# A change to a kernel

A Trainium2 kernel in raw Bass. Each change is traced through the code before it is run; then its result is given, and at the end why.

## The inputs

From the reference program:

~~~python
kernel_name = 'mk_gnn_preln_d4_gnn_r8_d6eeb2'
~~~

The reference program's inputs, by name, type and shape:

~~~text
x: float32 [1250, 512]
src: int32 [21250]
dst: int32 [21250]
edge_attr_128: float32 [21250, 128]
edge_weight: float32 [21250]
edge_weight1: float32 [21250, 1]
L0_gnn_W_self: float32 [512, 512]
L0_gnn_W_neigh: float32 [512, 512]
L0_gnn_bias: float32 [512]
L0_gnn_gamma: float32 [512]
L0_gnn_beta: float32 [512]
L1_gnn_W1: float32 [512, 256]
L1_gnn_b1: float32 [256]
L1_gnn_W2: float32 [256, 512]
L1_gnn_b2: float32 [512]
L2_gnn_W1: float32 [512, 640]
L2_gnn_b1: float32 [512]
L2_gnn_W2: float32 [512, 512]
L2_gnn_b2: float32 [512]
L2_gnn_W_ih: float32 [1536, 512]
L2_gnn_W_hh: float32 [1536, 512]
L2_gnn_b_ih: float32 [1536]
L2_gnn_b_hh: float32 [1536]
L2_gnn_gamma: float32 [512]
L2_gnn_beta: float32 [512]
L2_gnn_run_mean: float32 [512]
L2_gnn_run_var: float32 [512]
L3_gnn_W: float32 [512, 512]
L3_gnn_b: float32 [512]
~~~

## The kernel

This version passes the check below. Parts that the changes do not touch are left out, as marked.

~~~python
from contextlib import ExitStack
import concourse.bass as bass
from concourse import mybir
ACT = mybir.ActivationFunctionType
ALU = mybir.AluOpType
AX = mybir.AxisListType
F32 = mybir.dt.float32
F32R = mybir.dt.float32r
BF16 = mybir.dt.bfloat16
I32 = mybir.dt.int32
N = 1250
E = 21250
D = 512
HID = 256
NB = 10
# ... lines 16 to 21 left out
LB = 125
LT = 18
# ... lines 24 to 27 left out
class Engine:
    def __init__(self, sem):
        self.sem, self.n, self.ops, self.seen = sem, 0, [], {}
    def wait(self, *after):
        for t in after:
            if t is None:
                continue
            if isinstance(t, list):
                self.wait(*t)
                continue
            sem, value = t
            if self.seen.get(sem.name, 0) < value:
                self.seen[sem.name] = value
                self.ops.append(lambda e, sem=sem, value=value: e.wait_ge(sem, value))
    def do(self, fn, *after):
        self.wait(*after)
        self.n += 1
        self.ops.append(lambda e: fn(e).then_inc(self.sem, 1))
        return (self.sem, self.n)
    def quiet(self, fn, *after):
        self.wait(*after)
        self.ops.append(fn)
    def last(self):
        return (self.sem, self.n)
    def flag(self, cell, *after):
        self.wait(*after)
        def fn(e):
            self.reg = e.alloc_register("flag_" + self.sem.name)
            e.reg_load(self.reg, cell)
        self.ops.append(fn)
    def note(self):
        self.n += 1
        self.ops.append(lambda e: e.sem_inc(self.sem, 1))
        return (self.sem, self.n)
# ... lines 62 to 69 left out
class Slot:
    def __init__(self, sem):
        self.sem, self.n = sem, 0
    def load(self, eng, out, in_, *after):
        eng.wait(*after)
        self.n += 16
        eng.ops.append(lambda e: e.dma_start(out, in_).then_inc(self.sem, 16))
        return (self.sem, self.n)
def rows(b):
    return 128 if b < NB - 1 else N - 128 * (NB - 1)
def got(e, sem, n):
    e.wait_ge(sem, n)
    e.sem_inc(sem, -n)
def chain_ops(e, sem, *fns):
    for fn in fns:
        fn(e).then_inc(sem, 1)
        got(e, sem, 1)
def weave(*gens):
    gens = list(gens)
    while gens:
        for g in list(gens):
            if next(g, gens) is gens:
                gens.remove(g)
def gnn(nc, io, out):
    ctx = ExitStack()
    sem = lambda name: ctx.enter_context(nc.semaphore(name))
    BASE = 16512
    def sb(name, shape, dt, off):
        return nc.alloc_sbuf_tensor_at(name, shape, dt, offset=BASE + off)
    slots = {}
    def slot(name):
        if name not in slots:
            slots[name] = Slot(sem("d_" + name))
        return slots[name]
    pe, act, dve, pool, sp = (Engine(sem(n)) for n in ("s_pe", "s_act", "s_dve", "s_pool", "s_sp"))
    off = 0
    def const(name, shape, dt):
        nonlocal off
# ... lines 108 to 126 left out
    P_WP = off
    WP = const("wp", [128, 6, 320], BF16)
    SIDX = const("sidx", [128, 180], I32)
    SDL = const("sdl", [128, 180], BF16)
# ... lines 131 to 154 left out
    P_X = 19552
    assert off <= P_X, off
    P_LO = P_X + 20480
    P_HI = P_LO + 51200
    P_Y = P_HI + 51200
    P_W = P_Y + 20480
    P_H = P_W + 23296
# ... lines 162 to 165 left out
    WSN = [[sb(f"wsn{m}{p}", [128, 4, D], F32R, P_LO + 8192 * (2 * m + p)) for p in range(2)] for m in range(2)]
    WRAW = [sb(f"wraw{m}", [128, 4, D], F32, P_LO + 32768 + 8192 * m) for m in range(2)]
    BROW = sb("brow", [128, D], F32, P_LO + 49152)
    AW = sb("AW", [128, NB, NB, 128], F32, P_LO)
# ... lines 170 to 177 left out
    LR = sb("LR", [128, NB, 2 * ROW], I32, P_W)
    LASTF = sb("lastf", [128, NB], F32, P_W + 1376)
    TH = sb("th", [128, NW + 10], F32, P_W + 1440)
    CMP = sb("cmp", [128, NB, NW + 10], BF16, P_W + 2752)
# ... lines 182 to 186 left out
    W1S = [sb(f"w1s{p}", [128, NB, 128], F32, P_W + 5120 * p) for p in range(2)]
    OH = [sb(f"oh{p}", [128, 128, 4], BF16, P_W + 10240 + 3264 * p) for p in range(4)]
    RR = [sb(f"rr{p}", [128, 40, 7, 4], BF16, P_W + 10240 + 3264 * p + 1024) for p in range(4)]
    H = [sb(f"h{p}", [128, D], F32, P_H + 2048 * p) for p in range(2)]
    HT = [[sb(f"ht{s}{p}", [128, 4, 128], F32R, P_H + 4096 + 4096 * s + 2048 * p) for p in range(2)] for s in range(2)]
    XR = [sb(f"xr{i}", [128, D], F32, P_T + 2048 * i) for i in range(3)]
    W1RAW = sb("w1raw", [128, 4, HID], F32, P_Y + 16384)
    W1P = [sb(f"w1p{p}", [128, 4, HID], F32R, P_W1 + 4096 * p) for p in range(2)]
    Y = [sb(f"y{p}", [128, NB, HID], F32R, P_Y + 10240 * p) for p in range(2)]
    AHI = sb("AHI", [128, NB, NB, 128], F32R, P_HI)
    ALO = sb("ALO", [128, NB, NB, 128], F32R, P_LO)
    X1S = [sb(f"x1s{p}", [128, NB, HID], F32R, P_W + 10240 * p) for p in range(2)]
    JUNK = sb("junk", [128, D], F32, P_W + 20480)
    T1 = [sb(f"t1{i}", [128, HID], F32, P_T + 1024 * i) for i in range(2)]
    XF = [sb(f"xf{i}", [128, HID], F32, P_T + 2048 + 1024 * i) for i in range(2)]
    B2R = sb("b2r", [128, D], F32, P_T + 4096)
    W2RAW = sb("w2raw", [128, 2, D], F32, P_H)
    W2P = [sb(f"w2p{p}", [128, 2, D], F32R, P_H + 4096 + 4096 * p) for p in range(2)]
    AG = [[sb(f"ag{s}{p}", [128, 2, D], F32R, P_Y + 8192 * s + 4096 * p) for p in range(2)] for s in range(2)]
    T2 = [GAM, BET]
    HTF = [sb("htf0", [128, NB, 4, 128], F32R, P_LO), sb("htf1", [128, NB, 4, 128], F32R, P_HI)]
    VARAW = sb("varaw", [128, 4, D], F32, P_W1)
    VBRAW = sb("vbraw", [128, D], F32, P_T + 2048)
    V1R = sb("v1r", [128, D], F32, P_T)
    VA = [sb(f"va{p}", [128, 4, D], F32R, P_LO + 20480 + 8192 * p) for p in range(2)]
    VB = [sb(f"vb{p}", [128, D], F32R, P_LO + 36864 + 2048 * p) for p in range(2)]
    PB = [sb(f"pb{i}", [128, D], F32, P_W + 2048 * i) for i in range(2)]
# ... lines 214 to 221 stand in the diff
    V2 = [sb(f"v2{p}", [128, 4, D], F32R, P_HI + 20480 + 8192 * p) for p in range(2)]
    TS = [sb(f"ts{i}", [128, D], F32, P_HI + 36864 + 2048 * i) for i in range(2)]
    TT = [sb(f"tt{p}", [128, 4, 256], F32R, P_HI + 40960 + 4096 * p) for p in range(2)]
    DKS = sb("dks", [65, 1280], F32, P_HI + 40960)
    B2S = sb("b2s", [65, D], F32, P_HI + 46080)
    AGT = [sb("agt0", [128, 4, 1280], F32R, P_Y), sb("agt1", [128, 4, 1280], F32R, P_X)]
    DK = sb("dk", [65, 1280], F32R, P_GAM)
    B2K = sb("b2k", [65, D], F32R, P_WP + 1536)
    IO_S = sb("io_s", [128, LB + 1, 6], BF16, P_WP)
    PVR = sb("pvr", [40, 128], F32, P_OC)
    PV = sb("pv", [128, 40], F32, P_OC + 640)
    PK = sb("pk", [128, 20], F32, P_OC + 800)
    GW_ = [[sb("gw00", [128, 2, 4, 384], F32R, P_LO + 32768), sb("gw01", [128, 2, 4, 384], F32R, P_W)],
           [sb("gw10", [128, 2, 4, 384], F32R, P_HI + 20480), sb("gw11", [128, 2, 4, 384], F32R, P_HI + 32768)]]
    X3 = sb("x3", [128, NB, D], F32, P_W + 12288)
    gb = [P_W1 + 2048 * i for i in range(4)] + [P_T + 2048 * i for i in range(3)] + [P_LO + 45056 + 2048 * i for i in range(3)]
    GB = [[sb(f"gb{i}{n}", [128, D], F32, gb[5 * i + n]) for n in range(5)] for i in range(2)]
    W3RAW = sb("w3raw", [128, 4, D], F32, P_LO + 20480)
    W3 = [sb("w30", [128, 4, D], F32R, P_LO + 32768), sb("w31", [128, 4, D], F32R, P_W)]
    G3 = [sb("g30", [128, NB, D], F32R, P_X), sb("g31", [128, NB, D], F32R, P_Y)]
    A1R = [sb(f"a1r{i}", [128, NB, 128], F32, P_LO + 5120 * i) for i in range(2)]
    A1 = [[sb(f"a1{i}0", [128, NB, 128], F32R, P_LO + 10240 + 5120 * i), sb(f"a1{i}1", [128, NB, 128], F32R, P_HI + 5120 * i)] for i in range(2)]
# ... lines 244 to 247 left out
    def bank(b, n=1):
        return PS[:, 512 * b:512 * (b + n)]
    imprecise = dict(allow_small_or_imprecise_dtypes=True)
    pool.do(lambda e: e.iota(TH[:, 0:NW], [[4, NW]], base=0, channel_multiplier=0, **imprecise))
    c_th = pool.do(lambda e: e.iota(TH[:, NW:], [[LB, 10]], base=0, channel_multiplier=0, **imprecise))
    for t in MV:
        pool.do(lambda e, t=t: e.memset(t[:, :, :], 1.0))
    for t in VC + VD:
        pool.do(lambda e, t=t: e.memset(t[:, :], 1.0))
    for t in (ONE_B, ONE_F, DR):
        pool.do(lambda e, t=t: e.memset(t[:, :], 1.0))
# ... lines 259 to 262 left out
    c_id = pool.do(lambda e: e.tensor_scalar(IDENT[:, :], IDI[:, :], 0.0, None, op0=ALU.is_equal), c_idi)
# ... lines 264 to 266 left out
    c_io = pool.do(lambda e: e.iota(TBASE[:, :], [[LB, 10], [0, LT]], base=62, channel_multiplier=0, **imprecise))
# ... lines 268 to 271 left out
    def load_x(eng, b):
        l_x[b] = slot(f"x{b}").load(eng, X[:rows(b), b, :], io["x"][128 * b:128 * b + rows(b), :])
    def load_w(eng, m, k):
        src = io["L0_wsT" if m == 0 else "L0_wnT"]
        l_w[m][k] = slot(f"w{m}{k}").load(eng, WRAW[m][:, k, :], src[128 * k:128 * (k + 1), :])
    load_x(sp, 0)
    l_lr = slot("lr").load(act, LR[:125, :, :], ei17.rearrange("(p i) c -> p i c", i=NB))
# ... lines 279 to 282 left out
    for b in range(2, NB):
        load_x(sp, b)
        if b == 2:
            l_br = slot("brow").load(sp, BROW[:, :], io["L0_bias"].partition_broadcast(128))
# ... lines 287 to 331 left out
    weave(ln0_stats((0,)), row_starts())
    t_cmp = t_cmp[0]
    t_h, t_tr, t_hth, t_htl, t_sg, t_s, t_gh, t_gl = ({} for _ in range(8))
    t_wh = [[None] * 4, [None] * 4]
    t_wl = [[None] * 4, [None] * 4]
    def wsplit(m, k):
        t_wh[m][k] = act.do(lambda e: e.activation(WSN[m][0][:, k, :], WRAW[m][:, k, :], ACT.Copy), l_w[m][k])
        t_wl[m][k] = dve.do(lambda e: e.tensor_tensor(WSN[m][1][:, k, :], WRAW[m][:, k, :], WSN[m][0][:, k, :].bitcast(F32), ALU.subtract), t_wh[m][k])
    def norm_relu(l, b, src, scale, *after):
        n = rows(b)
        h = (H3 if l == 4 else H)[b % 2]
        t_h[l, b] = act.do(lambda e: e.activation(h[:n, :], src, ACT.Relu, bias=NMR[l][:n, b:b + 1], scale=scale[:n, :]), *after)
    def trans(l, b, ps, *after):
        n = rows(b)
        h = (H3 if l == 4 else H)[b % 2]
        for k in range(4):
# ... lines 348 to 350 left out
            else:
                t_tr[l, b] = pe.do(fn)
    def ht_hi(l, b, ps, hi, *after):
        n = rows(b)
        src = ps.rearrange("p (k n) -> p k n", k=4)[:, :, :n]
        t_hth[l, b] = act.do(lambda e: e.activation(hi[:, :, :n], src, ACT.Copy), t_tr[l, b], *after)
    def ht_lo(l, b, ps, hi, lo, *after):
        n = rows(b)
        src = ps.rearrange("p (k n) -> p k n", k=4)[:, :, :n]
        t_htl[l, b] = dve.do(lambda e: e.tensor_tensor(lo[:, :, :n], src, hi[:, :, :n].bitcast(F32), ALU.subtract), t_hth[l, b], *after)
    def sg(b):
        n = rows(b)
        hi, lo = HT[b % 2]
        banks = (bank(2 + b % 2), bank(4 + b % 2))
        mm = [(m, w, k, p) for k in range(4) for p, w in ((0, 0), (0, 1), (1, 0)) for m in range(2)]
        for j, (m, w, k, p) in enumerate(mm):
            f = lambda e, m=m, w=w, k=k, p=p: e.matmul(banks[m][:n, :], HT[b % 2][p][:, k, :n], WSN[m][w][:, k, :],
                                                       start=(k == 0 and p == w == 0), stop=(k == 3 and p == 1))
            pe.wait((t_htl if p else t_hth)[0, b], (t_wl if w else t_wh)[m][k])
            if j == 0:
                pe.wait(t_s.get(b - 2), t_gh.get(b - 2), t_gl.get(b - 2))
# ... lines 372 to 375 left out
    def sg_evac(b):
        n = rows(b)
        s, g = bank(2 + b % 2), bank(4 + b % 2)
        t_gh[b] = act.do(lambda e: e.activation(G[0][:n, b, :], g[:n, :], ACT.Copy), t_sg[b])
        t_s[b] = dve.do(lambda e: e.tensor_tensor(X[:n, b, :], s[:n, :], BROW[:n, :], ALU.add), t_sg[b], l_br, t_h[0, b])
        t_gl[b] = dve.do(lambda e: e.tensor_tensor(G[1][:n, b, :], g[:n, :], G[0][:n, b, :].bitcast(F32), ALU.subtract), t_gh[b])
# ... lines 382 to 387 left out
        fn = lambda e, i=i: e.matmul(bank(6)[:1, 8:18], ONE_B[:125, :], CMP[:125, i, NW:], start=(i == 0), stop=(i == NB - 1))
# ... lines 389 to 394 left out
        dve.do(lambda e, j=j: e.tensor_scalar(IDX[:125, j, 0:2], bank(6)[:125, 0:2], float(N - TR), float(j), ALU.min, ALU.add), t_cnt)
# ... lines 396 to 400 left out
    for g in range(3):
        for t, src, lst, name in ((GI, ei17, l_gi, "gi"), (GF, ef17, l_gf, "gf")):
            s = slot(f"{name}{g}")
            pool.wait(t_idx)
            for j in range(TR):
                s.n += 16
                pool.ops.append(lambda e, g=g, j=j, t=t, src=src, s=s: e.indirect_dma_start(
                    t[:GN[g], g, j, :], None, src, bass.IndirectOffsetOnAxis(ap=IDX[:GN[g], j, g:g + 1], axis=0)).then_inc(s.sem, 16))
            lst[g] = (s.sem, s.n)
    sp.wait(t_offs)
    s_mi = slot("mi")
    for b in range(NB):
        h, r = divmod(b, 5)
        s_mi.n += 32
        def fn(e, b=b, h=h, r=r):
            v = e.value_load(OFFS[0:1, b:b + 1], min_val=0, max_val=E - LCAP)
            for a in range(2):
                e.dma_start(MI[LT * r:LT * (r + 1), h, a, :], io["sd"][a:a + 1, bass.ds(v, LCAP)].rearrange("a (j p) -> (a j) p", p=128)).then_inc(s_mi.sem, 16)
        sp.ops.append(fn)
    l_mi = (s_mi.sem, s_mi.n)
# ... lines 421 to 459 left out
        ps = bank(6 + g % 2)
# ... lines 461 to 470 left out
        ps = bank(6 + g % 2)
# ... lines 472 to 486 left out
    t_c2 = {}
# ... lines 488 to 498 left out
        ps = bank(7)
# ... lines 500 to 569 left out
    q_ld, q_oh, q_mm, q_ev, q_cs, q_sum, q_st, q_nx, q_v, q_dr, q_dt, q_ns, q_w, q_fx, q_gi, q_z, q_ts = (
        sem("q_" + n) for n in ("ld", "oh", "mm", "ev", "cs", "sum", "st", "nx", "v", "dr", "dt", "ns", "w", "fx", "gi", "z", "ts"))
# ... lines 572 to 579 left out
    SB = sb("sb", [128, 1], F32, P_LO + 11392)
# ... lines 581 to 591 left out
    def general1_sp(e):
        for m in range(3):
            with e.Fori(0, NB) as i:
                with e.Fori(0, SN) as t:
                    got(e, q_mm, 1)
                    for a in range(2):
                        e.dma_start(SDI[:, a, 0:1], io["sd"][a:a + 1, bass.ds(t * SE, SE)].rearrange("a (e o) -> (a e) o", o=1)).then_inc(q_ld, 16)
                    if m:
                        e.dma_start(SWT[:, 0:1], io["wf"][m - 1:m, bass.ds(t * SE, SE)].rearrange("a (e o) -> (a e) o", o=1)).then_inc(q_ld, 16)
# ... lines 601 to 605 left out
                if m == 0:
                    e.dma_start(nsd[bass.ds(i * 128, 128), :], SX[:, :]).then_inc(q_dr, 16)
                else:
                    e.dma_start(amat[m - 1, bass.ds(i * 128, 128), :], SA[:, :, :].rearrange("p q d -> p (q d)")).then_inc(q_dr, 16)
                if m < 2:
                    e.dma_start(degd[m:m + 1, bass.ds(i * 128, 128)], SROW[:, :]).then_inc(q_dr, 16)
# ... lines 612 to 624 left out
    def general1_dve(e):
# ... lines 626 to 628 left out
        for m in range(3):
            chain_ops(e, q_v, lambda e: e.memset(SB[:, :], 0.0))
            with e.Fori(0, NB):
                e.memset(SQ[:, :, :], 0.0).then_inc(q_oh, 1)
                with e.Fori(0, SN):
# ... lines 634 to 644 left out
                    e.tensor_tensor(SQ[:, :, :], SM[:, :].unsqueeze(2).to_broadcast([SE, NB, 128]),
                                    SR[:, :].unsqueeze(1).to_broadcast([SE, NB, 128]), ALU.mult).then_inc(q_oh, 1)
# ... lines 647 to 709 left out
    for b in range(NB):
# ... lines 711 to 713 left out
        if b + 1 < NB:
            hi, lo = HT[(b + 1) % 2]
# ... lines 716 to 759 left out
    def build(i, k):
        x, w0, nw = batch(i, k)
        o, r = OH[x % 4], RR[x % 4]
        ps = pair(x)[:, 512 * (x % 2):512 * (x % 2 + 1)]
        pe.wait(t_oh[x], t_ev.get(x - 4 + (x + 1) % 2))
        if x == 0:
            pe.wait(t_gh[9], t_gl[9], t_gh[8], t_gl[8])
        if x == 2:
            pe.wait(t_c2["flag"], t_codes[2], t_deg["l"])
# ... lines 769 to 783 left out
        for m, (dst, after) in enumerate(((C[i % 2][:, :, :], [t_prw.get(i - 2)]),
                                          (AW[:, i, :, :], [t_sg[NB - 1], t_s[NB - 1], t_ms9]),
                                          (W1S[i % 2][:, :, :], [l_st.get(i - 2), t_cmp, t_cnt]))):
# ... lines 787 to 796 left out
    def selfloop(i):
        n = rows(i)
        pool.wait(t_all[i])
# ... lines 800 to 806 left out
    def product(i, part):
        n = rows(i)
        ps = bank(2 + i % 2)
        mm = [(q, p) for q in range(NB) for p in range(2)]
        for j in range((0, 7, 14)[part], (7, 14, 20)[part]):
# ... lines 812 to 814 left out
            if j == 0:
                pe.wait(t_all[i], t_s[8], t_s[9], t_gh[9], t_gl[9], t_pr.get(i - 2))
# ... lines 817 to 849 left out
    def y_prod(j):
        n = rows(j)
        ps = bank(1)[:n, 0:HID]
        hi, lo = HT[j % 2]
        mm = [(k, a, w) for k in range(4) for a, w in ((0, 0), (0, 1), (1, 0))]
        for x, (k, a, w) in enumerate(mm):
            fn = lambda e, k=k, a=a, w=w, x=x: e.matmul(ps, HT[j % 2][a][:, k, :n], W1P[w][:, k, :], start=(x == 0), stop=(x == 11))
            pe.wait((t_htl if a else t_hth)[2, j], t_w1)
            if x == 0:
                pe.wait(t_yh.get(j - 1), t_yl.get(j - 1))
# ... lines 860 to 939 left out
    t_p1, t_xf, t_xh, t_xl, t_p2, t_agh, t_agl, t_w2, t_t2, t_ss, t_x2, t_hadd, t_p, t_pb = ({} for _ in range(14))
# ... lines 941 to 945 left out
    def prod1(d):
        n = rows(d)
        ps = bank(2 + d % 2)[:n, 0:HID]
        mm = [(q, a, w) for q in range(NB) for a, w in ((0, 0), (0, 1), (1, 0))]
        for x, (q, a, w) in enumerate(mm):
            kk = rows(q)
            fn = lambda e, q=q, a=a, w=w, kk=kk, x=x: e.matmul(ps, (AHI, ALO)[a][:kk, d, q, :n], Y[w][:kk, q, :], start=(x == 0), stop=(x == len(mm) - 1))
            if x == 0:
                pe.wait(t_ah[d], t_al[d], t_yh[9], t_yl[9], t_yh[8], t_yl[8], t_pr[8], t_pr[9], t_xf.get(d - 2))
# ... lines 955 to 969 left out
    for d in range(NB):
# ... lines 971 to 975 left out
        weave(*work)
        work = []
    weave(conv1(NB - 1))
    l_v1 = slot("v1r").load(sp, V1R[:, :], io["L2_b1"].partition_broadcast(128), t_xl[9], t_xl[8])
    l_vb = slot("vbraw").load(sp, VBRAW[:, :], io["L2_W1T"][D:D + 128, :], t_xl[9], t_xl[8])
    CH = [(0, 4), (4, 4), (8, 2)]
    def prod2(c):
        b0, nb = CH[c]
        for f in range(2):
            ps = bank(4 + 2 * (c % 2) + f)[:, 0:128 * nb]
            mm = [(q, a, w) for q in range(NB) for a, w in ((0, 0), (1, 0), (0, 1))]
            for x, (q, a, w) in enumerate(mm):
# ... lines 988 to 990 left out
                if x == 0:
                    pe.wait(t_xl[9], t_agl.get((c - 2, f)), t_ev[max(t_ev)])
                if x < len(mm) - 1:
                    pe.quiet(fn)
                else:
                    t_p2[c, f] = pe.do(fn)
    def prod2_evac(c):
        b0, nb = CH[c]
        for f in range(2):
            ps = bank(4 + 2 * (c % 2) + f)[:, 0:128 * nb]
            hi, lo = AG[c % 2]
            t_agh[c, f] = act.do(lambda e, f=f, ps=ps: e.activation(hi[:, f, 0:128 * nb], ps, ACT.Copy), t_p2[c, f], t_p1[9], t_w2.get(3) if c == 2 else None)
            t_agl[c, f] = dve.do(lambda e, f=f, ps=ps: e.tensor_tensor(lo[:, f, 0:128 * nb], ps, hi[:, f, 0:128 * nb].bitcast(F32), ALU.subtract), t_agh[c, f])
            yield
    def w2prod(b):
        n = rows(b)
        c = b // 4
        ps = bank(2 + b % 2)[:n, :]
        j = 128 * (b % 4)
        mm = [(f, a, w) for f in range(2) for a, w in ((0, 0), (0, 1), (1, 0))]
        for x, (f, a, w) in enumerate(mm):
            fn = lambda e, f=f, a=a, w=w, x=x: e.matmul(ps, AG[c % 2][a][:, f, j:j + n], W2P[w][:, f, :], start=(x == 0), stop=(x == 5))
            pe.wait(t_agh[c, f], t_agl[c, f], t_w2p)
            if x == 0:
                pe.wait(t_t2.get(b - 2), t_xf[9], t_xf[8])
            if x < 5:
                pe.quiet(fn)
            else:
                t_w2[b] = pe.do(fn)
    def conv2(b):
        n = rows(b)
        t_t2[b] = dve.do(lambda e: e.scalar_tensor_tensor(T2[b % 2][:n, :], bank(2 + b % 2)[:n, :], DINV[:n, b:b + 1], B2R[:n, :], ALU.mult, ALU.add),
                         t_w2[b], l_b2, t_x2.get(b - 2), t_ss.get(b - 2), t_x1[9], t_xb[9])
# ... lines 1024 to 1045 left out
    pd = nc.dram_tensor("p_scratch", [N, D], F32).ap()
    xhd = nc.dram_tensor("xh_scratch", [N, D], F32).ap()
    l_pd, l_xh = {}, {}
    def add_h(b):
        n = rows(b)
        t_hadd[b] = pool.do(lambda e: e.tensor_tensor(X[:n, b, :], X[:n, b, :], H[b % 2][:n, :], ALU.add), t_h[3, b], t_x2[b])
        l_xh[b] = slot("xh").load(sp, xhd[128 * b:128 * b + n, :], X[:n, b, :], t_hadd[b])
    def p_prod(b):
        n = rows(b)
        ps = bank(6 + b % 2)[:n, :]
        mm = [(k, a, w) for k in range(4) for a, w in ((0, 0), (0, 1), (1, 0))]
        for x, (k, a, w) in enumerate(mm):
            fn = lambda e, k=k, a=a, w=w, x=x: e.matmul(ps, HTF[a][:, b, k, :n], VA[w][:, k, :], start=(x == 0), stop=(x == 11))
            pe.wait((t_htl if a else t_hth)[3, b], t_va[w][k])
            if x == 0:
                pe.wait(t_pb.get(b - 2), t_agl[1, 0], t_agl[1, 1])
            if x < 11:
                pe.quiet(fn)
            else:
                t_p[b] = pe.do(fn)
    def p_evac(b):
        n = rows(b)
        t_pb[b] = dve.do(lambda e: e.tensor_tensor(PB[b % 2][:n, :], bank(6 + b % 2)[:n, :], V1R[:n, :], ALU.add), t_p[b], l_v1, l_pd.get(b - 2), t_p2[2, 0], t_p2[2, 1])
        yield
        l_pd[b] = slot(f"pd{b % 2}").load(sp, pd[128 * b:128 * b + n, :], PB[b % 2][:n, :], t_pb[b])
    prod2(0)
    weave(prod2_evac(0))
# ... lines 1073 to 1075 left out
    for k in range(4):
        t_va[0].append(act.do(lambda e, k=k: e.activation(VA[0][:, k, :], VARAW[:, k, :], ACT.Copy), l_va, t_p2[1, 0], t_p2[1, 1]))
        t_va[1].append(pool.do(lambda e, k=k: e.tensor_tensor(VA[1][:, k, :], VARAW[:, k, :], VA[0][:, k, :].bitcast(F32), ALU.subtract), t_va[0][k]))
    t_vb.append(act.do(lambda e: e.activation(VB[0][:, :], VBRAW[:, :], ACT.Copy), l_vb, t_p2[1, 0], t_p2[1, 1]))
    t_vb.append(pool.do(lambda e: e.tensor_tensor(VB[1][:, :], VBRAW[:, :], VB[0][:, :].bitcast(F32), ALU.subtract), t_vb[0]))
    for p in range(2):
        t_pad = pool.do(lambda e, p=p: e.memset(HTF[p][:, NB - 1, :, N - 1152:].bitcast(F32), 0.0), t_p2[0, 0], t_p2[0, 1])
    weave(prod2_evac(1))
    for st in range(NB + 5):
        if st < NB:
            w2prod(st)
            weave(conv2(st))
        if st == 3:
            prod2(2)
            weave(prod2_evac(2))
        b = st - 3
        if 0 <= b < NB:
            norm_relu(3, b, X[:rows(b), b, :], YD[b + 1][:, 1:2], t_ln[3][b], t_x2[b], t_tr.get((3, b - 2)), t_hadd.get(b - 2), t_w2p)
            add_h(b)
            trans(3, b, bank(b % 2), t_hth.get((3, b - 2)), t_htl.get((3, b - 2)))
            ht_hi(3, b, bank(b % 2), HTF[0][:, b], t_p2[0, 0], t_p2[0, 1], t_p2[1, 1] if b > 3 else None, t_p2.get((2, 1)) if b > 7 else None)
# ... lines 1097 to 1102 left out
        if 0 <= st - 1 < NB:
            work = [chain2(st - 1, st - 2), seq(*other)]
            weave(*work)
            weave(l1_add(st - 1))
        elif 0 <= st - 2 < NB:
            weave(chain2(st - 1, st - 2), seq(*other))
        else:
            weave(seq(*other))
    t_io = pool.do(lambda e: e.iota(IO_S[:, :, :], [[1, LB + 1], [0, 6]], base=-62, channel_multiplier=0, **imprecise), t_build[max(t_build)], t_oh[max(t_oh)])
    for p, t in ((0, t_p2[2, 1]), (1, t_hadd[9])):
        t_apad = pool.do(lambda e, p=p: e.memset(AGT[p][:, :, N:].bitcast(F32), 0.0), t, t_w2[9], (slot("xh").sem, slot("xh").n))
    l_v2 = slot("v2raw").load(sp, V2RAW[:, :, :], io["L2_W2T"].rearrange("(k p) o -> p k o", p=128), t_va)
    t_v2 = [[], []]
    for k in range(4):
        t_v2[0].append(act.do(lambda e, k=k: e.activation(V2[0][:, k, :], V2RAW[:, k, :], ACT.Copy), l_v2, t_p2[2, 1]))
        t_v2[1].append(pool.do(lambda e, k=k: e.tensor_tensor(V2[1][:, k, :], V2RAW[:, k, :], V2[0][:, k, :].bitcast(F32), ALU.subtract), t_v2[0][k]))
    t_k = [pool.do(lambda e: e.memset(DKS[:, :], 0.0), t_p2[2, 1]), pool.do(lambda e: e.memset(B2S[:, :], 0.0))]
    t_k = [pool.do(lambda e: e.memset(DK[:, :].bitcast(F32), 0.0), t_x2[9], t_xf[9]),
           pool.do(lambda e: e.memset(B2K[:, :].bitcast(F32), 0.0), t_oh[max(t_oh)])]
    for r in (0, 32, 64):
        l_k = [slot("dks").load(sp, DKS[r:r + 1, :N], degd[0:1, 0:N], t_k),
               slot("b2s").load(sp, B2S[r:r + 1, :], io["L2_b2"].rearrange("(a n) -> a n", a=1), t_k)]
    for r in (0, 32, 64):
        t_k = [act.do(lambda e, r=r: e.activation(DK[r:r + 1, :], DKS[r:r + 1, :], ACT.Copy), l_k),
               act.do(lambda e, r=r: e.activation(B2K[r:r + 1, :], B2S[r:r + 1, :], ACT.Copy), l_k)]
    t_k = t_k + [dve.do(lambda e: e.tensor_tensor(DK[64:65, :], DKS[64:65, :], DK[64:65, :].bitcast(F32), ALU.subtract), t_k),
                 dve.do(lambda e: e.tensor_tensor(B2K[32:33, :], B2S[32:33, :], B2K[32:33, :].bitcast(F32), ALU.subtract), t_k)]
    for p in range(2):
        t_tpad = pool.do(lambda e, p=p: e.memset(TT[p][:, :, 2 * LB:].bitcast(F32), 0.0), t_k)
    r0 = 0
    for name, n in (("L2_b_ih", 12), ("L2_b_hh", 12), ("L2_gamma", 4), ("L2_beta", 4), ("L2_run_mean", 4), ("L2_run_var", 4)):
        l_pv = slot("pvr").load(sp, PVR[r0:r0 + n, :], io[name].rearrange("(m p) -> m p", p=128), t_build[max(t_build)])
        r0 += n
    NU = NB * LT // 2
    UB = LT // 2
    t_ea, t_eal, t_z, t_zp, t_zh, t_zl, t_sc, t_s2, t_ts, t_tt, t_tth, t_ttl, t_ag, t_agth, t_agtl = ({} for _ in range(15))
    l_ea, l_zp = {}, {}
# ... lines 1140 to 1146 stand in the diff
            if i:
                v = v + 128 * i
            e.dma_start(EAR[c % 3][:, :, :].rearrange("p t n -> p (t n)"), io["eaT"][:, bass.ds(v, 768)]).then_inc(s.sem, 16)
        sp.ops.append(fn)
        l_ea[c] = (s.sem, s.n)
    def ea_split(u):
# ... lines 1153 to 1170 stand in the diff
    def z_prod(u):
        for h in range(2):
            ps = bank(2 * (u % 2) + h)
            for x, (a, w) in enumerate(((0, 0), (0, 1), (1, 0))):
                fn = lambda e, a=a, w=w, x=x, h=h, ps=ps: e.matmul(ps, EA[u % 4][a][:, h, :], VB[w][:, :], start=(x == 0), stop=(x == 2))
                pe.wait((t_eal if a else t_ea)[u], t_vb, t_zp.get(u - 2), t_hth[3, 8], t_htl[3, 8], t_hth[3, 9], t_htl[3, 9], t_t2[8], t_t2[9])
                if (h, x) == (1, 2):
                    t_z[u] = pe.do(fn)
# ... lines 1179 to 1210 stand in the diff
        ps = bank(4 + b % 2)
        for k in range(4):
            fn = lambda e, k=k: e.transpose(ps[:, 128 * k:128 * k + LB], TS[b % 2][:LB, 128 * k:128 * (k + 1)], IDENT[:LB, :LB])
            if k < 3:
                pe.quiet(fn, t_ts[b], l_tf[b])
            else:
                t_tt[b] = pe.do(fn)
    def tt_hi(b):
        hi = TT[0][:, :, LB * (b % 2):LB * (b % 2 + 1)]
        t_tth[b] = act.do(lambda e: e.activation(hi, tview(b), ACT.Copy), t_tt[b], t_ag.get(b // 2 - 1), t_tpad)
    def tt_lo(b):
        hi, lo = (TT[p][:, :, LB * (b % 2):LB * (b % 2 + 1)] for p in range(2))
        t_ttl[b] = dve.do(lambda e: e.tensor_tensor(lo, tview(b), hi.bitcast(F32), ALU.subtract), t_tth[b], t_ag.get(b // 2 - 1))
        yield
    def agg(j, m):
        ps = bank(6 + m // 2)[:, 256 * (m % 2):256 * (m % 2 + 1)]
        pe.quiet(lambda e: e.matmul(ps, B2K[:, 128 * m:128 * (m + 1)], DK[:, 2 * LB * j:2 * LB * j + 256], start=True, stop=False),
                 t_k, t_agth.get(j - 1), t_agtl.get(j - 1), t_pb[8], t_pb[9])
        mm = [(k, a, w) for k in range(4) for a, w in ((0, 0), (1, 0), (0, 1))]
        for x, (k, a, w) in enumerate(mm):
            fn = lambda e, k=k, a=a, w=w, x=x: e.matmul(ps, V2[w][:, k, 128 * m:128 * (m + 1)], TT[a][:, k, :], start=False, stop=(x == 11))
            pe.wait(*((t_ttl if a else t_tth)[2 * j + i] for i in range(2)), t_v2)
            if (m, x) == (3, 11):
                t_ag[j] = pe.do(fn)
            else:
                pe.quiet(fn)
    def agg_hi(j):
        src = bank(6, 2).rearrange("p (m n) -> p m n", m=4)[:, :, :2 * LB]
        dst = AGT[0][:, :, 2 * LB * j:2 * LB * (j + 1)]
        t_agth[j] = act.do(lambda e: e.activation(dst, src, ACT.Copy), t_ag[j], t_w2[9], t_apad)
    def agg_lo(j):
        src = bank(6, 2).rearrange("p (m n) -> p m n", m=4)[:, :, :2 * LB]
        dst, hi = (AGT[p][:, :, 2 * LB * j:2 * LB * (j + 1)] for p in (1, 0))
        t_agtl[j] = dve.do(lambda e: e.tensor_tensor(dst, src, hi.bitcast(F32), ALU.subtract), t_agth[j], t_apad)
        yield
    t_gate, t_gwh, t_gwl = {}, {}, {}
    l_gw = {}
    def load_gw(m):
        out, src = GRAW[:, :, :, :].rearrange("p a k n -> p (a k) n"), io["L2_Wg"][m].rearrange("p a k n -> p (a k) n")
        for a, b, after in ((0, 8, t_z.get(NU - 1)),) if m == 0 else ((0, 8, t_gwl[m - 1]),):
            l_gw[m] = slot(f"graw{a}").load(sp, out[:, a:b, :], src[:, a:b, :], after)
# ... lines 1252 to 1255 left out
    UO = sb("uo", [SE, 5, LB], F32, P_H + 3072)
    UT = sb("ut", [LB, D], F32, P_H + 6144)
    def general2_sp(e):
        for g in range(2):
            with e.Fori(0, SN) as t:
                got(e, q_mm, 1)
                for a in range(2):
                    e.dma_start(UI[:, a:a + 1], io["sd"][a:a + 1, bass.ds(t * SE, SE)].rearrange("a (e o) -> (a e) o", o=1)).then_inc(q_ld, 16)
                e.dma_start(UE[:, :], io["eaT"][:, bass.ds(t * SE, SE)]).then_inc(q_ld, 16)
# ... lines 1265 to 1274 left out
    def general2_pool(e):
        for g in range(2):
            with e.Fori(0, SN):
                got(e, q_ld, 48)
                e.indirect_dma_start(UP[:, :], None, pd, bass.IndirectOffsetOnAxis(ap=UI[:, 0:1], axis=0)).then_inc(q_gi, 16)
        got(e, q_w, 1)
    def general2_pe(e):
        def spread(start, stop):
            got(e, q_oh, 1)
            for j in range(5):
                t = e.matmul(bank(j)[:LB, :], UO[:, j, :], UP[:, :], start=start, stop=stop)
# ... lines 1286 to 1296 left out
    def general2_dve(e):
        for ticket in [t_hth[3, 9], t_htl[3, 9], t_pb[9], t_pb[8], t_t2[8], t_t2[9], l_pd[8], l_pd[9], t_io, t_h[3, 9], t_tr[3, 9], t_hadd[8], t_hadd[9], *t_vb]:
            e.wait_ge(*ticket)
        chain_ops(e, q_v, lambda e: e.memset(SDL[:, :], 2000.0), lambda e: e.memset(UP[:, :], 0.0))
        for g in range(2):
            e.memset(UO[:, :, :], 0.0).then_inc(q_oh, 1)
            with e.Fori(0, SN):
                got(e, q_z, 1)
                chain_ops(
                    e, q_v,
                    lambda e: e.tensor_tensor(UP[:, :], bank(5)[:SE, :], UP[:, :], ALU.add),
                    lambda e: e.tensor_scalar(UP[:, :], UP[:, :], 0.0, None, ALU.max),
                    lambda e: e.tensor_scalar(UF[:, 0:1], UI[:, 1:2], float(62 + 5 * LB * g), None, ALU.subtract),
                    *(lambda e, j=j: e.tensor_scalar(UO[:, j, :], IO_S[:SE, :LB, 0], float(LB * j), UF[:, 0:1], ALU.add, ALU.is_equal) for j in range(4)))
                e.tensor_scalar(UO[:, 4, :], IO_S[:SE, :LB, 0], float(4 * LB), UF[:, 0:1], ALU.add, ALU.is_equal).then_inc(q_oh, 1)
            got(e, q_ev, 1)
            e.memset(UO[:, :, :], 0.0).then_inc(q_oh, 1)
            for j in range(5):
                got(e, q_ev, 1)
                chain_ops(e, q_v, lambda e: e.tensor_copy(UT[:, :], bank(j)[:LB, :]))
                e.sem_inc(q_st, 1)
            got(e, q_nx, 1)
        e.sem_inc(q_w, 3)
    for eng, part in ((sp, general2_sp), (pool, general2_pool), (pe, general2_pe), (dve, general2_dve)):
        eng.branch(part)
    l_tf = {}
    def fix_t(b):
        sp.wait(t_ts[b])
        def fix(e):
            e.dma_start(TS[b % 2][:LB, :], tsd[b]).then_inc(q_ts, 16)
# ... lines 1327 to 1381 stand in the diff
    t = dve.do(lambda e: e.tensor_scalar(PK[:, 16:20], PV[:, 36:40], 1e-5, None, ALU.add), t_pv)
    res = []
    weave(rsqrt(PK[:, 16:20], PK[:, 8:12], 4, [t], res))
    t = dve.do(lambda e: e.tensor_tensor(PK[:, 8:12], PK[:, 8:12], PV[:, 24:28], ALU.mult), res[0])
    t = dve.do(lambda e: e.tensor_tensor(PK[:, 12:16], PK[:, 8:12], PV[:, 32:36], ALU.mult), t)
    t_pk = dve.do(lambda e: e.tensor_tensor(PK[:, 12:16], PV[:, 28:32], PK[:, 12:16], ALU.subtract), t)
    t_gr, t_gz, t_tn, t_gn, t_hh, t_gd, t_gt, t_x3 = ({} for _ in range(8))
    l_x3 = {}
    for b in range(NB):
        l_x3[b] = slot("x3").load(sp, X3[:rows(b), b, :], xhd[128 * b:128 * b + rows(b), :], t_z[NU - 1], t_zl[NU - 1], t_sc[NU - 1], (slot("xh").sem, slot("xh").n))
    l_x3 = l_x3[NB - 1]
    def gw_split(m):
        hi, lo = GW_[m % 2]
        t_gwh[m] = []
        for a in range(2):
            t_gwh[m].append(act.do(lambda e, a=a: e.activation(hi[:, a, :, :], GRAW[:, a, :, :], ACT.Copy), l_gw[m], t_gate.get((m - 2, 2, 3)), t_z[NU - 1], t_sc[NU - 1], t_ag[NB // 2 - 1] if m else None))
        ts = []
        for a in range(2):
            ts.append(pool.do(lambda e, a=a: e.tensor_tensor(lo[:, a, :, :], GRAW[:, a, :, :], hi[:, a, :, :].bitcast(F32), ALU.subtract), t_gwh[m][a]))
        t_gwl[m] = ts
    def gates(m, c):
# ... lines 1403 to 1405 left out
        hi, lo = GW_[m % 2]
        w2 = (hi, lo)
        for x, (g, mats) in enumerate(((0, (1, 0)), (2, (1,)), (2, (0,)), (1, (1, 0)))):
            ps = bank(4 * i + x)[:, :n]
            mm = [(mat, k, a, w) for mat in mats for k in range(4) for a, w in ((0, 0), (1, 0), (0, 1))]
            for y, (mat, k, a, w) in enumerate(mm):
# ... lines 1412 to 1414 left out
                if y == 0:
                    pe.wait(t_gwh[m], t_gwl[m], t_agth[NB // 2 - 1], t_agtl[NB // 2 - 1], t_pad, t_apad, free_gate(m, c, x))
# ... lines 1417 to 1420 left out
    def prev(m, c, d):
        x = 3 * m + c - d
        return divmod(x, 3) if x >= 0 else None
    def free_gate(m, c, x):
        q = prev(m, c, 2)
        if q is None:
            return [t_zp[NU - 1], t_zp[NU - 2], t_tth[NB - 1], t_ttl[NB - 1], t_tth[NB - 2], t_ttl[NB - 2], t_pv, t_agth[NB // 2 - 1], t_agtl[NB // 2 - 1]]
        return [t_x3[q]] if x == 0 else [t_tn[q]] if x in (1, 2) else [t_gz[q]]
    def gru(m, c):
# ... lines 1430 to 1434 left out
        after = [t_gd[q], t_gt[q]] if q else [t_sc[NU - 1], t_z[NU - 1], t_v2]
# ... lines 1436 to 1443 left out
        t = dve.do(lambda e: e.tensor_tensor(DD, HH, T, ALU.subtract), t_gn[m, c], t_hh[m, c], after)
# ... lines 1445 to 1455 left out
        ps = bank(4 * i)
# ... lines 1457 to 1471 left out
    for s3 in range(13):
        m, c = divmod(s3, 3)
        if s3 < 12:
# ... lines 1475 to 1479 left out
            weave(gru(m, c))
        if s3 >= 1:
            weave(gru_out(*divmod(s3 - 1, 3)))
    l_w3 = slot("w3raw").load(sp, W3RAW[:, :, :], io["L3_WT"].rearrange("(k p) o -> p k o", p=128), t_gwh[3], t_gwl[3])
    l_b3 = slot("b3r").load(sp, B3R[:, :], io["L3_b"].partition_broadcast(128), t_gt[3, 2], t_gt[3, 1], t_gd[3, 2])
    t_w3 = [[], []]
    for k in range(4):
        t_w3[0].append(act.do(lambda e, k=k: e.activation(W3[0][:, k, :], W3RAW[:, k, :], ACT.Copy), l_w3, t_gate[2, 2, 3]))
        t_w3[1].append(pool.do(lambda e, k=k: e.tensor_tensor(W3[1][:, k, :], W3RAW[:, k, :], W3[0][:, k, :].bitcast(F32), ALU.subtract), t_w3[0][k]))
    t_g3, t_g3h, t_g3l, t_a1h, t_a1l, t_o, t_xo = ({} for _ in range(7))
    l_a1, l_out = {}, {}
    def load_a1(b):
        l_a1[b] = slot(f"a1r{b % 2}").load(sp, A1R[b % 2][:, :, :rows(b)], aw1d[b].rearrange("p (q d) -> p q d", q=NB)[:, :, :rows(b)],
                                           t_a1h.get(b - 2), t_a1l.get(b - 2), l_st[8], l_st[9], t_gate[3, 2, 3])
    def a1_split(b):
        n = rows(b)
        t_a1h[b] = act.do(lambda e: e.activation(A1[b % 2][0][:, :, :n], A1R[b % 2][:, :, :n], ACT.Copy), l_a1[b], t_o.get(b - 2), t_gate[3, 2, 3])
        t_a1l[b] = pool.do(lambda e: e.tensor_tensor(A1[b % 2][1][:, :, :n], A1R[b % 2][:, :, :n], A1[b % 2][0][:, :, :n].bitcast(F32), ALU.subtract), t_a1h[b], t_o.get(b - 2), t_hh[3, 2])
# ... lines 1498 to 1507 left out
    def g3_prod(b):
        n = rows(b)
        ps = bank(2 + b % 2)[:n, :]
        mm = [(k, a, w) for k in range(4) for a, w in ((0, 0), (0, 1), (1, 0))]
        for x, (k, a, w) in enumerate(mm):
            fn = lambda e, k=k, a=a, w=w, x=x: e.matmul(ps, HT3[b % 2][a][:, k, :n], W3[w][:, k, :], start=(x == 0), stop=(x == 11))
            pe.wait((t_htl if a else t_hth)[4, b], t_w3[w][k])
            if x == 0:
                pe.wait(t_g3h.get(b - 2), t_g3l.get(b - 2))
# ... lines 1517 to 1520 left out
    def g3_hi(b):
        n = rows(b)
        t_g3h[b] = act.do(lambda e: e.activation(G3[0][:n, b, :], bank(2 + b % 2)[:n, :], ACT.Copy), t_g3[b], t_gate[3, 2, 3])
    def g3_lo(b):
        n = rows(b)
        t_g3l[b] = dve.do(lambda e: e.tensor_tensor(G3[1][:n, b, :], bank(2 + b % 2)[:n, :], G3[0][:n, b, :].bitcast(F32), ALU.subtract), t_g3h[b])
        yield
    def o_prod(b):
        n = rows(b)
        ps = bank(4 + b % 2)[:n, :]
        mm = [(q, a, w) for q in range(NB) for a, w in ((0, 0), (0, 1), (1, 0))]
        for x, (q, a, w) in enumerate(mm):
            kk = rows(q)
            fn = lambda e, q=q, a=a, w=w, kk=kk, x=x: e.matmul(ps, A1[b % 2][a][:kk, q, :n], G3[w][:kk, q, :], start=(x == 0), stop=(x == len(mm) - 1))
            if x == 0:
                pe.wait(t_a1h[b], t_a1l[b], t_g3h[9], t_g3l[9], t_xo.get(b - 2))
# ... lines 1537 to 1540 left out
    def out_add(b):
# ... lines 1542 to 1544 left out
        l_out[b] = slot(f"out{b % 2}").load(sp, out[128 * b:128 * b + n, :], X3[:n, b, :], t_xo[b])
    t_xb3 = {}
    for c, (b0, nb) in enumerate(CH):
        for b in range(b0, b0 + nb):
            weave(lnstat(4, b, X3[:rows(b), b, :], t_x3[3, c]))
# ... lines 1550 to 1553 left out
    for b in range(NB + 1):
        if b < NB:
# ... lines 1556 to 1559 left out
            hi, lo = HT3[b % 2]
# ... lines 1561 to 1572 left out
    sp.wait(*l_out.values())
# ... lines 1574 to 1615 left out
~~~

## The check

Each version is built for the chip and then run in the instruction-level simulator with its race detector on. The run must end, and the outputs must be finite and agree with the reference within bounds. A version can fail by a data race, a semaphore race, a deadlock, NaN or inf, wrong values, a read of memory that it has not written, or a refusal by the build. The simulator fills memory that was never written with NaN and refuses most reads of bytes that still belong to an earlier tile.

## Change 1, to the kernel above

~~~diff
--- before.py
+++ after.py
@@ -214,8 +214,8 @@
     GRAW = sb("graw", [128, 2, 4, 384], F32, P_LO + 20480)
     EAR = [sb(f"ear{i}", [128, 6, 128], F32, P_LO + 40960 + 3072 * i) for i in range(3)]
     EA = [[sb(f"ea{i}{p}", [128, 2, 128], F32R, P_LO + 20480 + 1024 * (2 * i + p)) for p in range(2)] for i in range(4)]
-    SH = [sb(f"sh{i}", [128, LB + 1, 6], F32R, P_W + 3072 * i) for i in range(2)]
-    ZP = [sb(f"zp{i}", [128, 2, D], F32, P_W + 6144 + 4096 * i) for i in range(5)]
+    SH = [sb(f"sh{i}", [128, LB + 1, 6], F32R, (P_W, P_W + 3072, P_LO + 28672)[i]) for i in range(3)]
+    ZP = [sb(f"zp{i}", [128, 2, D], F32, P_W + (6144 + 4096 * i if i < 5 else 43008)) for i in range(6)]
     ZSH = [sb(f"zsh{i}", [128, 2, D], F32R, P_W + 26624 + 4096 * i) for i in range(3)]
     ZSL = [sb("zsl0", [128, 2, D], F32R, P_W + 38912), sb("zsl1", [128, 2, D], F32R, P_LO + 32768)]
     V2RAW = sb("v2raw", [128, 4, D], F32, P_W1)
@@ -1140,7 +1140,7 @@
     def load_ea(c):
         b, i = divmod(6 * c, LT)
         s = slot(f"ear{c % 3}")
-        sp.wait(t_ea.get(3 * (c - 3) + 2), t_eal.get(3 * (c - 3) + 2), t_p2[2, 1], t_p2[2, 0])
+        sp.wait([t_eal.get(3 * (c - 3) + i) for i in range(3)], t_p2[2, 1], t_p2[2, 0])
         s.n += 16
         def fn(e):
             v = e.value_load(OFFS[0:1, b:b + 1], min_val=0, max_val=E - LCAP)
@@ -1153,18 +1153,31 @@
         raw = EAR[u // 3 % 3][:, 2 * (u % 3):2 * (u % 3) + 2, :]
         hi, lo = EA[u % 4]
         t_ea[u] = act.do(lambda e: e.activation(hi[:, :, :], raw, ACT.Copy), l_ea[u // 3], t_z.get(u - 4), t_p[9], l_pd[8], l_pd[9])
-        t_eal[u] = pool.do(lambda e: e.tensor_tensor(lo[:, :, :], raw, hi[:, :, :].bitcast(F32), ALU.subtract), t_ea[u])
+        t_eal[u] = (dve if added(u) else pool).do(lambda e: e.tensor_tensor(lo[:, :, :], raw, hi[:, :, :].bitcast(F32), ALU.subtract), t_ea[u])
+    def added(u):
+        return u % 2 == 1 and u < NU - 8
+    slot_of, last_in = {}, {}
+    def zslot(u):
+        if u not in slot_of:
+            i = 3 * added(u) + sum(added(x) == added(u) for x in range(u)) % 3
+            slot_of[u] = (i, last_in.get(i))
+            last_in[i] = u
+        return slot_of[u]
     def gather(u):
-        s = slot(f"zp{u % 5}")
-        pool.wait(t_zl.get(u - 5), l_pd[8], l_pd[9], t_c2["c"], t_tr[3, 8], t_tr[3, 9], t_w2[9], t_hadd[9])
+        i, before = zslot(u)
+        s = slot(f"zp{i}")
+        pool.wait(t_zl.get(before), l_pd[8], l_pd[9], t_c2["c"], t_tr[3, 8], t_tr[3, 9], t_w2[9], t_hadd[9])
+        op = dict(compute_op=ALU.add) if added(u) else {}
+        if added(u):
+            pool.wait(t_zp[u])
         for h in range(2):
             s.n += 16
             pool.ops.append(lambda e, h=h: e.indirect_dma_start(
-                ZP[u % 5][:, h, :], None, pd, bass.IndirectOffsetOnAxis(ap=SIDX[:, 2 * u + h:2 * u + h + 1], axis=0)).then_inc(s.sem, 16))
+                ZP[i][:, h, :], None, pd, bass.IndirectOffsetOnAxis(ap=SIDX[:, 2 * u + h:2 * u + h + 1], axis=0), **op).then_inc(s.sem, 16))
         l_zp[u] = (s.sem, s.n)
     def scatter_rows(g):
-        t_s2[g] = dve.do(lambda e: e.tensor_tensor(SH[g % 2][:, :, :], IO_S[:, :, :], SDL[:, 6 * g:6 * g + 6].unsqueeze(1).to_broadcast([128, LB + 1, 6]), ALU.is_equal),
-                         t_io, t_c2["c"], t_sc.get(3 * (g - 2) + 2), t_p[9], t_pb[9], l_pd[8], l_pd[9])
+        t_s2[g] = dve.do(lambda e: e.tensor_tensor(SH[g % 3][:, :, :], IO_S[:, :, :], SDL[:, 6 * g:6 * g + 6].unsqueeze(1).to_broadcast([128, LB + 1, 6]), ALU.is_equal),
+                         t_io, t_c2["c"], [t_sc.get(3 * (g - 3) + i) for i in range(3)], t_p[9], t_pb[9], l_pd[8], l_pd[9])
         yield
     def zbank(u):
         return bank(2 * (u % 2), 2)
@@ -1179,32 +1192,41 @@
                 else:
                     pe.quiet(fn)
     def z_add(u):
-        z = ZP[u % 5][:, :, :].rearrange("p h n -> p (h n)")
-        t_zp[u] = dve.do(lambda e: e.tensor_tensor(z, zbank(u), z, ALU.add), t_z[u], l_zp[u])
-        yield
-    def z_hi(u):
-        t_zh[u] = act.do(lambda e: e.activation(ZSH[u % 3][:, :, :], ZP[u % 5][:, :, :], ACT.Relu), t_zp[u], t_sc.get(u - 3), t_v2)
-    def z_lo(u):
-        t_zl[u] = dve.do(lambda e: e.scalar_tensor_tensor(ZSL[u % 2][:, :, :], ZP[u % 5][:, :, :], 0.0, ZSH[u % 3][:, :, :].bitcast(F32), ALU.max, ALU.subtract),
-                         t_zh[u], t_sc.get(u - 2), t_pb[9], t_pb[8], t_p[9])
-        yield
-    def scatter(u):
-        b, j = divmod(u, UB)
+        z = ZP[zslot(u)[0]][:, :, :].rearrange("p h n -> p (h n)")
+        if added(u):
+            t_zp[u] = act.do(lambda e: e.activation(z, zbank(u), ACT.Copy), t_z[u], t_zl.get(zslot(u)[1]), t_pb[9], t_w2[9], t_tr[3, 9], t_tr[3, 8], t_hadd[9], t_hadd[8], l_pd[8], l_pd[9])
+        else:
+            t_zp[u] = dve.do(lambda e: e.tensor_tensor(z, zbank(u), z, ALU.add), t_z[u], l_zp[u])
+    def z_hi(k):
+        u = order[k]
+        t_zh[u] = act.do(lambda e: e.activation(ZSH[k % 3][:, :, :], ZP[zslot(u)[0]][:, :, :], ACT.Relu), t_zp[u], l_zp[u], t_sc.get(before(k, 3)), t_v2)
+    def z_lo(k):
+        u = order[k]
+        t_zl[u] = dve.do(lambda e: e.scalar_tensor_tensor(ZSL[k % 2][:, :, :], ZP[zslot(u)[0]][:, :, :], 0.0, ZSH[k % 3][:, :, :].bitcast(F32), ALU.max, ALU.subtract),
+                         t_zh[u], t_sc.get(before(k, 2)), t_pb[9], t_pb[8], t_p[9])
+    def scatter(k):
+        u = order[k]
+        b = u // UB
+        mates = [x for x in order if x // UB == b]
         ps = bank(4 + b % 2)[:LB, :]
         for h in range(2):
             t = 2 * u + h
             for p in range(2):
-                z = (ZSH[u % 3], ZSL[u % 2])[p]
-                fn = lambda e, p=p, h=h, t=t, z=z: e.matmul(ps, SH[t // 6 % 2][:, :LB, t % 6], z[:, h, :], start=(j == h == p == 0), stop=(j == UB - 1 and h == p == 1))
+                z = (ZSH[k % 3], ZSL[k % 2])[p]
+                first, end = u == mates[0] and h == p == 0, u == mates[-1] and h == p == 1
+                fn = lambda e, h=h, t=t, z=z, first=first, end=end: e.matmul(ps, SH[t // 6 % 3][:, :LB, t % 6], z[:, h, :], start=first, stop=end)
                 pe.wait(t_s2[t // 6], t_zh[u], t_zl[u] if p else None)
-                if j == h == p == 0:
+                if first:
                     pe.wait(t_tth.get(b - 2), t_ttl.get(b - 2), t_agl[1, 0], t_agl[1, 1], t_agl[0, 0], t_agl[0, 1])
                 if h == p == 1:
                     t_sc[u] = pe.do(fn)
                 else:
                     pe.quiet(fn)
+        if u == mates[-1]:
+            t_scb[b] = t_sc[u]
+        return u == mates[-1]
     def t_out(b):
-        t_ts[b] = act.do(lambda e: e.activation(TS[b % 2][:LB, :], bank(4 + b % 2)[:LB, :], ACT.Copy), t_sc[UB * b + UB - 1], t_tt.get(b - 2), t_p2[2, 1])
+        t_ts[b] = act.do(lambda e: e.activation(TS[b % 2][:LB, :], bank(4 + b % 2)[:LB, :], ACT.Copy), t_scb[b], t_tt.get(b - 2), t_p2[2, 1])
     def tview(b):
         return bank(4 + b % 2).rearrange("p (k n) -> p k n", k=4)[:, :, :LB]
     def t_trans(b):
@@ -1327,55 +1349,64 @@
             e.wait_ge(q_ts, 16 * (b + 1))
         sp.branch(fix)
         l_tf[b] = sp.note()
+    AHEAD, LAG = 4, 3
+    turn = {u: u + AHEAD * added(u) for u in range(NU)}
+    order = sorted(range(NU), key=lambda u: (turn[u], u))
+    t_scb = {}
+    def before(k, n):
+        return order[k - n] if k >= n else None
     for c in range(3):
         load_ea(c)
-    for u in range(4):
-        gather(u)
-        if u < 3:
-            ea_split(u)
+    for u in range(3):
+        ea_split(u)
+    ahead = [u for u in range(NU) if not added(u)]
+    for u in range(3):
+        gather(ahead.pop(0))
     load_ea(3)
-    weave(scatter_rows(0))
-    LAG = 3
-    for u in range(NU + LAG + 10):
-        v = u - LAG
-        b, j = divmod(v, UB)
-        old = b - 1 if 1 <= b <= NB else None
-        if u < NU:
-            z_prod(u)
-        if 0 <= v < NU:
-            scatter(v)
-        if old is not None:
-            if j == 1:
-                t_trans(old)
-            if old % 2 and 3 <= j <= 6:
-                agg(old // 2, j - 3)
-        if u < NU:
-            weave(z_add(u))
-        if old is not None and j == 2:
-            tt_hi(old)
-        if old is not None and old % 2 and j == 7:
-            agg_hi(old // 2)
-        if u < NU:
-            z_hi(u)
-        if 0 <= u - 1 < NU:
-            weave(z_lo(u - 1))
+    for g in range(3):
+        weave(scatter_rows(g))
+    k, rows_made, later = 0, 3, {}
+    def consume(k):
+        nonlocal rows_made
+        at = lambda x, *fns: later.setdefault(k + x, []).extend(fns)
+        for fn in later.pop(k, []):
+            fn()
+        v = k - LAG
+        if 0 <= v < NU and scatter(v):
+            b = order[v] // UB
+            at(1, lambda: t_out(b), lambda: fix_t(b))
+            at(3, lambda: t_trans(b))
+            at(4, lambda: tt_hi(b))
+            at(5, lambda: weave(tt_lo(b)))
+            if b % 2:
+                for m in range(4):
+                    at(6 + m, lambda m=m: agg(b // 2, m))
+                at(10, lambda: agg_hi(b // 2))
+                at(11, lambda: weave(agg_lo(b // 2)))
+        if k < NU:
+            z_hi(k)
+        if 0 <= k - 1 < NU:
+            z_lo(k - 1)
+        if rows_made < NU // 3 and all(3 * (rows_made - 3) + i in t_sc for i in range(3)):
+            weave(scatter_rows(rows_made))
+            rows_made += 1
+    for u in range(NU):
+        z_prod(u)
+        z_add(u)
         if u + 3 < NU:
             ea_split(u + 3)
             if (u + 3) % 3 == 2 and (u + 3) // 3 + 3 < NU // 3:
                 load_ea((u + 3) // 3 + 3)
-        if u + 4 < NU:
-            gather(u + 4)
-        if 0 <= v < NU:
-            if v % 3 == 0 and v // 3 + 1 < NU // 3:
-                weave(scatter_rows(v // 3 + 1))
-            if j == UB - 1:
-                t_out(b)
-                fix_t(b)
-        if old is not None:
-            if j == 2:
-                weave(tt_lo(old))
-            if old % 2 and j == 7:
-                weave(agg_lo(old // 2))
+        if added(u):
+            gather(u)
+        while k < NU and turn[order[k]] <= u:
+            consume(k)
+            k += 1
+        while ahead and ahead[0] <= u + 4 and zslot(ahead[0])[1] in t_zl:
+            gather(ahead.pop(0))
+    while k < NU + LAG or later:
+        consume(k)
+        k += 1
     t_pv = pe.do(lambda e: e.transpose(bank(7)[:, 0:40], PVR[:, :], IDENT[:40, :40]), l_pv, t_agth[NB // 2 - 1], t_agtl[NB // 2 - 1])
     t_pv = dve.do(lambda e: e.tensor_copy(PV[:, :], bank(7)[:, 0:40]), t_pv)
     t_pk = dve.do(lambda e: e.tensor_tensor(PK[:, 0:8], PV[:, 0:8], PV[:, 12:20], ALU.add), t_pv)
~~~

### Trace

1. The hunks in order.
 - Hunk 1: `SH` gets a third buffer at P_LO+28672, and `ZP` a sixth at P_W+43008.
 - Hunk 2: `load_ea` waits on the three `t_eal` of chunk c-3 and drops `t_ea`.
 - Hunk 3: `t_eal` moves to DVE for `added(u)`; `added` and `zslot` are new; `gather` may accumulate; `SH` is indexed mod 3.
 - Hunk 4: for added units `z_add` is an ACT copy followed by an accumulating gather. `z_hi`, `z_lo` and `scatter` run in `order`, and `t_scb` is new.
 - Hunk 5: the main loop becomes `consume(k)` with a `later` table.

2. Size and place of the new buffers. `SH[2]` is 126·6·4 = 3024 bytes, P_LO+28672..31696. `EA` ends at 28672 and `ZSL[1]` starts at 32768, so neither is touched. The earlier owner is `VA[1]` (28672..36864), read by `p_prod`; `scatter_rows` waits `t_p[9]`. `ZP[5]` is P_W+43008..47104. P_W is 16512+19552+20480+51200+51200+20480 = 179424, so the end is 226528, under 229376.

3. Does `GRAW` (P_LO+20480..32768) overwrite `SH[2]` too early? `load_gw(0)` waits only `t_z.get(NU - 1)`, while group 29 (29 % 3 = 2) is still read by scatters of units 87 to 89. The load is on `sp`. The call itself is left out, but the ticket exists only after `z_prod(89)`, and the printed main loop has no such call, so it comes after the loop. By then `fix_t(9)` has queued `sp.wait(t_ts[9])`, and `t_out(9)` waits `t_scb[9]`, the last scatter. The `l_x3` loads on `sp` also wait `t_sc[NU - 1]`. Closed.

4. Who owns the bytes of `ZP[5]` before? P_T and P_W1 are set in left-out lines, but the sizes used (12288 for H and HT, 6144 for T, 8192 for W1) put at least one of the two regions there in either order. The last owners are `V2RAW`, `V1R` and `VBRAW`. The ACT copy of unit 5 is the first write to slot 5. It has no `t_v2` in its list, but `consume(0)` in iteration 0 queued `z_hi(0)` on ACT with a wait on `t_v2`, both lists. `V1R` is covered by `t_pb[9]`; `VBRAW` by `t_z[u]`, since PE waited `t_vb`. Slots 3 and 4 lie over OH, JUNK and H; `t_w2[9]`, `t_tr`, `t_hadd` cover these, and builds precede `prod2` through `t_ev[max(t_ev)]`.

5. The order. NU = 90; added units are 1,3..81. `order` = 0,2,4,1,6,3,8,5,10,7,12... An even u from 4 to 82 sits at position u-2 and an added u at u+2, with small shifts near the end: ...80,77,82,79,83,84,81,85,86,87,88,89 at 78..89. All 90 appear.

6. Added slots. Unit 7 reuses slot 3 from unit 1. `t_zl[1]` is made in `consume(4)` (unit 6, turn 6), before `z_add(7)`. Unit 81 follows 75 at position 77; `z_lo` runs in `consume(78)` at turn 80. The ticket is present each time, not None. It follows `z_hi`, which waited `l_zp`, so the old accumulating DMA is finished too.

7. Accumulating gather. `pool.wait(t_zp[u])` comes before it, so the DMA reads the landed copy. The Trainium skill's DMA page allows accumulation only from GpSimd, which is the queue used, and warns about another access beside it. The two halves h are disjoint, `z_hi` waits the full 32 increments, and `z_lo` follows `z_hi`. `pd` and `ZP` are both fp32. Repeated indices are on the source side, which the page permits. The keyword's acceptance by the builder is not shown.

8. Is any ordinary gather missing at its `z_add`? Units 0,2,4 are issued first. Unit 6 needs `t_zl[0]` from `consume(1)` at turn 2: issued at the end of u=2. Middle: even u needs unit u-6, whose `z_lo` comes at turn u-5; issued at u-4. End: 83 at u=79, 84 at 81, 85 at 83, 86 at 84, 87 at 85, 88 at 86, 89 at 87. None is late, so no KeyError; waits name only earlier tickets, so no cycle forms.

9. `ZSH[k % 3]` and `ZSL[k % 2]`. `consume(k)` scatters k-3 first, then `z_hi(k)` waits `t_sc` of k-3, and `z_lo(k-1)` waits that of (k-1)-2 = k-3. For small k, `before` gives None and `get(None)` is None. Good.

10. `SH` groups. Unit u uses group u//3. Group g is made once group g-3 is scattered: for even g the last position is 3g-5 and the first use 3g-2; for odd g, 3g-6 against 3g-1. End: group 26 finishes at position 81 and group 29 starts at 87; group 25 at 79 and group 28 at 83; group 24 at 75 and group 27 at 80. `t_s2` always exists, and the wait covers all three readers.

11. PSUM accumulation. Blocks b and b+1 interleave, but in banks 4 and 5, so one `start` cannot clear the other. Block 0 ends at position 9 and `tt_lo(0)` is five consumes later, at 14; block 2 starts at 16. Block 1: 19+5 = 24 against 26. Block 6: 63+5 = 68 against 70. Block 7: 73+5 = 78 against 80. `later` runs before `scatter` in a consume, so `t_tth` and `t_ttl` exist when the first matmul waits. Start and stop follow `mates` in `order`: block 0 has 0 first and 7 last.

12. `agg` and TT. `agg(0,3)` comes at 19+9 = 28 and `tt_hi(2)` at 27+4 = 31, so `t_ag[0]` exists. Blocks 7 and 8: 82 against 85. The tail loop drains `later` through `agg_lo(4)` at k = 103. `fix_t` goes in rising b, matching `q_ts` values.

13. Banks 0 to 3: odd units' products are read by ACT from banks 2 and 3 until 81, then by DVE; `z_prod(u)` waits `t_zp[u-2]` on either engine. `free_gate` waits units 88 and 89, which transitively cover 81.

14. EA and EAR. The DVE or Pool lo write waits `t_ea[u]`, which waited `t_z[u-4]`. `load_ea(c)` is placed after the third split of chunk c-3, so all three `t_eal` exist, and each implies its `t_ea`. `z_add` and `z_lo` lost `yield` and are called plainly; `scatter_rows`, `tt_lo` and `agg_lo` kept theirs.

15. Later tiles: X3, GW_ and GB wait `t_sc[89]`. Unit 89 remains last in `order`, and its scatter follows `t_zl[89]`, after every use of ZP.

16. No fault stands. The riskiest new access is the `GRAW` load over `SH[2]`, closed by `sp.wait(t_ts[b])` in `fix_t(9)`; next is the accumulating DMA onto the ACT copy, closed by `pool.wait(t_zp[u])`. What remains is builder or simulator treatment of `compute_op` on an indirect gather. The forecast is a pass.

Verdict before the run: it passes the check (chance of passing: 85 in 100).

### Result

The version passed the check.

## Why change 1 passed

A near version failed with a data race:

~~~text
RaceCondition: Single-core race (core 0)
WRITE(sh0_254) without proper synchronization with prior op READ(sh0_254) which is PE instruction #2404, but this WRITE is only synchronized with PE instructions through #2397.
Prior Instruction I-3312 :  PE Matmult wait:S[s_act]>=283 out=[dt.float32@PS_set+2048:[[4096, 125], [1, 512]]] in=[dt.float32r@zsh0_263_set:[[1024, 128], [1, 512]], dt.float32r@sh0_254_set+2:[[756, 128], [6, 125]]] start_tensor_calc=False stop_tensor_calc=False tile_size=(128, 128) tile_position=(0, 0) 
[cut]
~~~

From that version to this one:

~~~diff
--- before.py
+++ after.py
@@ -1364,7 +1364,7 @@
         gather(ahead.pop(0))
     load_ea(3)
-    weave(scatter_rows(0))
-    weave(scatter_rows(1))
-    k, rows_made, later = 0, 2, {}
+    for g in range(3):
+        weave(scatter_rows(g))
+    k, rows_made, later = 0, 3, {}
     def consume(k):
         nonlocal rows_made
@@ -1388,5 +1388,5 @@
         if 0 <= k - 1 < NU:
             z_lo(k - 1)
-        if rows_made < NU // 3 and v >= 0 and (v >= NU or order[v] >= 3 * (rows_made - 2)):
+        if rows_made < NU // 3 and all(3 * (rows_made - 3) + i in t_sc for i in range(3)):
             weave(scatter_rows(rows_made))
             rows_made += 1
~~~

The easiest place to break was the reuse of the three `SH` buffers under the reordered scatters. `scatter_rows(g)` overwrites `SH[g % 3]` and waits on `[t_sc.get(3 * (g - 3) + i) for i in range(3)]`. By the code, `.get` yields None for a scatter not yet queued, and `Engine.wait` skips None, so the wait silently vanishes. `all(3 * (rows_made - 3) + i in t_sc for i in range(3))` prevents that. Groups 0 to 2 have no predecessor, so they are made beforehand with `rows_made` at 3.

The near version tested `order[v] >= 3 * (rows_made - 2)` instead. The order is 0, 2, 4, 1, ..., so for g = 3 the test is met at v = 2, unit 4. Unit 1 sits at position 3, and `t_sc.get(1)` is None.

The message reports an unordered write of `sh0` against a PE read at +2, with `zsh0` and bank 4 (PS+2048). Unit 1 fits: t = 2, `SH[0]`, k = 3 so `ZSH[0]`, block 0. The pair is likely this one, since unit 19 would show the same operands. In the passing version group 3 is written only after unit 1's scatter is queued, and its first use is position 8.

On a chip. No chip run of this version is shown, and a pass in the simulator leaves that open.

The trace in hindsight. The forecast was right, and step 10 decided it. It has group g made once group g-3 is scattered, and its positions recount: unit 1 at 3 against first use 8, group 26 ending at 81 against 87. Step 16 ranked the `GRAW` load and the accumulating DMA as riskiest, while the near run broke on the `SH` rewrite that step 10 closes. The pass settles the doubt in steps 7 and 16: the build and simulator accept `compute_op` on the indirect gather. Steps 3 and 4 leaned on left-out lines: the call of `load_gw` and the order of P_T and P_W1. The run agrees with both.

To carry over. When work is reordered and waits come from `dict.get`, check for each buffer rewrite that every reader's ticket already exists when the wait is queued; a threshold on the latest unit does not show that earlier-numbered units are done.
